# Next window's transpose and projections issued at the end of the attention stage, with a separate transposed-activation tile and new PSUM banks for the attention output

A Trainium2 kernel in raw Bass, reviewed for correctness before it was run.

## The reference

~~~python
import numpy as np
import jax
import jax.numpy as jnp
def _softmax(x, axis=-1):
    return jax.nn.softmax(x, axis=axis)
def _gelu(x):
    return jax.nn.gelu(x, approximate=True)
def _silu(x):
    return jax.nn.silu(x)
def _sigmoid(x):
    return jax.nn.sigmoid(x)
def _layernorm(x, axis=-1, eps=1e-05):
    m = jnp.mean(x, axis=axis, keepdims=True)
    v = jnp.var(x, axis=axis, keepdims=True)
    return (x - m) / jnp.sqrt(v + eps)
def _scatter_add(tgt, idx, src, axis=0):
    return tgt.at[idx].add(src)
def _segment_sum(src, seg, n):
    return jax.ops.segment_sum(src, seg, n)
kernel_name = 'mk_hybrid_d1_jaxref_r8_5d40c2'
def setup_inputs(seed: int=0):
    np.random.seed(seed)
    _w = jnp.asarray
    def _L0_attn_a_setup():
        import jax, jax.numpy as jnp
        import numpy as np
        N_HEAD = 16
        GAMMA_MIN = 0.9
        GAMMA_MAX = 0.999
        GN_EPS = 1e-05
        def _gammas(n_head):
            lo = float(np.log(1.0 - GAMMA_MAX))
            hi = float(np.log(1.0 - GAMMA_MIN))
            return 1.0 - jnp.exp(jnp.linspace(lo, hi, n_head, dtype=jnp.float32))
        key = jax.random.key(seed)
        ks = jax.random.split(key, 5)
        B, T, C = (2, 256, 128)
        scale = 0.02
        return {'x': jax.random.normal(ks[0], (B, T, C), dtype=jnp.float32), 'wq': jax.random.normal(ks[1], (C, C), dtype=jnp.float32) * scale, 'wk': jax.random.normal(ks[2], (C, C), dtype=jnp.float32) * scale, 'wv': jax.random.normal(ks[3], (C, C), dtype=jnp.float32) * scale, 'wo': jax.random.normal(ks[4], (C, C), dtype=jnp.float32) * scale, 'gn_w': jnp.ones((C,), dtype=jnp.float32), 'gn_b': jnp.zeros((C,), dtype=jnp.float32)}
    _L0_attn_a_in = _L0_attn_a_setup()
    def _L0_attn_b_setup():
        import jax, jax.numpy as jnp
        import numpy as np
        B, L, D = (4, 512, 128)
        def hippo_freqs(dim):
            n = np.arange(dim, dtype=np.float32)
            f = np.sqrt(2 * n + 1)
            f = f / f.max()
            return np.exp(-f * np.log(1250)).astype(np.float32)
        def _proj(z):
            mean = z.mean(axis=-1, keepdims=True)
            var = ((z - mean) ** 2).mean(axis=-1, keepdims=True)
            return (z - mean) / (jnp.sqrt(var) + 1e-06)
        key = jax.random.key(seed)
        ks = jax.random.split(key, 8)
        s = 1.0 / np.sqrt(D)
        return {'x': jax.random.normal(ks[0], (B, L, D), dtype=jnp.float32), 'omega': jnp.asarray(hippo_freqs(D)), 'log_gamma': jax.random.normal(ks[1], (D,), dtype=jnp.float32) - 3.0, 'dt': jnp.float32(0.1), 'W_psi': jax.random.uniform(ks[2], (2 * D, D), jnp.float32, -s, s), 'b_psi': jax.random.uniform(ks[3], (2 * D,), jnp.float32, -s, s), 'W_phi': jax.random.uniform(ks[4], (2 * D, D), jnp.float32, -s, s), 'b_phi': jax.random.uniform(ks[5], (2 * D,), jnp.float32, -s, s), 'W_gate': jax.random.uniform(ks[6], (D, D), jnp.float32, -s, s), 'b_gate': jax.random.uniform(ks[7], (D,), jnp.float32, -s, s)}
    _L0_attn_b_in = _L0_attn_b_setup()
    def _L0_ffn_setup():
        import jax, jax.numpy as jnp
        import numpy as np
        from jax import lax
        N_HEADS = 16
        TOP_K = 2
        N_EXPERTS = 8
        def layer_norm(x, w, b, eps=1e-05):
            mu = jnp.mean(x, axis=-1, keepdims=True)
            var = jnp.mean(jnp.square(x - mu), axis=-1, keepdims=True)
            return (x - mu) * lax.rsqrt(var + eps) * w + b
        def attention(x, w_qkv, b_qkv, w_o, b_o):
            B, T, D = x.shape
            dh = D // N_HEADS
            qkv = x @ w_qkv + b_qkv
            q, k, v = jnp.split(qkv, 3, axis=-1)
            q = q.reshape(B, T, N_HEADS, dh)
            k = k.reshape(B, T, N_HEADS, dh)
            v = v.reshape(B, T, N_HEADS, dh)
            scores = jnp.einsum('bqhd,bkhd->bhqk', q, k) / jnp.sqrt(jnp.float32(dh)).astype(x.dtype)
            probs = jax.nn.softmax(scores, axis=-1)
            ctx = jnp.einsum('bhqk,bkhd->bqhd', probs, v).reshape(B, T, D)
            return ctx @ w_o + b_o
        def moe_ff(x, w_gate, w1, b1, w2, b2):
            B, T, D = x.shape
            t = x.reshape(B * T, D)
            probs = jax.nn.softmax(t @ w_gate, axis=-1)
            tw, ti = lax.top_k(probs, TOP_K)
            tw = tw / jnp.sum(tw, axis=-1, keepdims=True)
            out = jnp.zeros_like(t)
            for e in range(N_EXPERTS):
                we = jnp.sum(jnp.where(ti == e, tw, 0.0), axis=-1)
                h = jax.nn.gelu(t @ w1[e] + b1[e]) @ w2[e] + b2[e]
                out = out + we[:, None] * h
            return out.reshape(B, T, D)
        key = jax.random.key(seed)
        ks = jax.random.split(key, 8)
        B, T, D, H, E = (4, 64, 128, 512, 8)
        s = lambda d: 1.0 / np.sqrt(d)
        return {'x': jax.random.normal(ks[0], (B, T, D), jnp.float32), 'ln1_w': jnp.ones((D,), jnp.float32), 'ln1_b': jnp.zeros((D,), jnp.float32), 'ln2_w': jnp.ones((D,), jnp.float32), 'ln2_b': jnp.zeros((D,), jnp.float32), 'w_qkv': jax.random.normal(ks[1], (D, 3 * D), jnp.float32) * s(D), 'b_qkv': jnp.zeros((3 * D,), jnp.float32), 'w_o': jax.random.normal(ks[2], (D, D), jnp.float32) * s(D), 'b_o': jnp.zeros((D,), jnp.float32), 'w_gate': jax.random.normal(ks[3], (D, E), jnp.float32) * s(D), 'w1': jax.random.normal(ks[4], (E, D, H), jnp.float32) * s(D), 'b1': jnp.zeros((E, H), jnp.float32), 'w2': jax.random.normal(ks[5], (E, H, D), jnp.float32) * s(H), 'b2': jnp.zeros((E, D), jnp.float32)}
    _L0_ffn_in = _L0_ffn_setup()
    _d = {'L0_attn_a_x': _L0_attn_a_in['x'], 'L0_attn_a_wq': _L0_attn_a_in['wq'], 'L0_attn_a_wk': _L0_attn_a_in['wk'], 'L0_attn_a_wv': _L0_attn_a_in['wv'], 'L0_attn_a_wo': _L0_attn_a_in['wo'], 'L0_attn_a_gn_w': _L0_attn_a_in['gn_w'], 'L0_attn_a_gn_b': _L0_attn_a_in['gn_b'], 'L0_attn_b_omega': _L0_attn_b_in['omega'], 'L0_attn_b_log_gamma': _L0_attn_b_in['log_gamma'], 'L0_attn_b_dt': _L0_attn_b_in['dt'], 'L0_attn_b_W_psi': _L0_attn_b_in['W_psi'], 'L0_attn_b_b_psi': _L0_attn_b_in['b_psi'], 'L0_attn_b_W_phi': _L0_attn_b_in['W_phi'], 'L0_attn_b_b_phi': _L0_attn_b_in['b_phi'], 'L0_attn_b_W_gate': _L0_attn_b_in['W_gate'], 'L0_attn_b_b_gate': _L0_attn_b_in['b_gate'], 'L0_ffn_ln1_w': _L0_ffn_in['ln1_w'], 'L0_ffn_ln1_b': _L0_ffn_in['ln1_b'], 'L0_ffn_ln2_w': _L0_ffn_in['ln2_w'], 'L0_ffn_ln2_b': _L0_ffn_in['ln2_b'], 'L0_ffn_w_qkv': _L0_ffn_in['w_qkv'], 'L0_ffn_b_qkv': _L0_ffn_in['b_qkv'], 'L0_ffn_w_o': _L0_ffn_in['w_o'], 'L0_ffn_b_o': _L0_ffn_in['b_o'], 'L0_ffn_w_gate': _L0_ffn_in['w_gate'], 'L0_ffn_w1': _L0_ffn_in['w1'], 'L0_ffn_b1': _L0_ffn_in['b1'], 'L0_ffn_w2': _L0_ffn_in['w2'], 'L0_ffn_b2': _L0_ffn_in['b2']}
    _x0 = _d['L0_attn_a_x']
    _d['L0_attn_a_x'] = jax.random.normal(jax.random.fold_in(jax.random.key(seed), 1), (16, 512, 128), dtype=_x0.dtype)
    del _x0
    return _d
def reference(L0_attn_a_x, L0_attn_a_wq, L0_attn_a_wk, L0_attn_a_wv, L0_attn_a_wo, L0_attn_a_gn_w, L0_attn_a_gn_b, L0_attn_b_omega, L0_attn_b_log_gamma, L0_attn_b_dt, L0_attn_b_W_psi, L0_attn_b_b_psi, L0_attn_b_W_phi, L0_attn_b_b_phi, L0_attn_b_W_gate, L0_attn_b_b_gate, L0_ffn_ln1_w, L0_ffn_ln1_b, L0_ffn_ln2_w, L0_ffn_ln2_b, L0_ffn_w_qkv, L0_ffn_b_qkv, L0_ffn_w_o, L0_ffn_b_o, L0_ffn_w_gate, L0_ffn_w1, L0_ffn_b1, L0_ffn_w2, L0_ffn_b2):
    def _L0_attn_a_ref(x, wq, wk, wv, wo, gn_w, gn_b):
        import jax, jax.numpy as jnp
        import numpy as np
        N_HEAD = 16
        GAMMA_MIN = 0.9
        GAMMA_MAX = 0.999
        GN_EPS = 1e-05
        def _gammas(n_head):
            lo = float(np.log(1.0 - GAMMA_MAX))
            hi = float(np.log(1.0 - GAMMA_MIN))
            return 1.0 - jnp.exp(jnp.linspace(lo, hi, n_head, dtype=jnp.float32))
        B, T, C = x.shape
        H = N_HEAD
        d = C // H
        gammas = _gammas(H)
        q = (x @ wq.T).reshape(B, T, H, d).transpose(0, 2, 1, 3)
        k = (x @ wk.T).reshape(B, T, H, d).transpose(0, 2, 1, 3)
        v = (x @ wv.T).reshape(B, T, H, d).transpose(0, 2, 1, 3)
        pos = jnp.arange(T, dtype=jnp.float32)
        dist = pos[:, None] - pos[None, :]
        causal = dist >= 0
        safe_dist = jnp.where(causal, dist, 0.0)
        D = jnp.where(causal, gammas[:, None, None] ** safe_dist, 0.0)
        scores = jnp.einsum('bhid,bhjd->bhij', q, k) * D
        y = jnp.einsum('bhij,bhjd->bhid', scores, v)
        y = y.transpose(0, 2, 1, 3)
        mean = y.mean(axis=(1, 3), keepdims=True)
        var = y.var(axis=(1, 3), keepdims=True)
        y = (y - mean) * jax.lax.rsqrt(var + GN_EPS)
        y = y.reshape(B, T, C) * gn_w + gn_b
        return y @ wo.T
    def _L0_attn_b_ref(x, omega, log_gamma, dt, W_psi, b_psi, W_phi, b_phi, W_gate, b_gate):
        import jax, jax.numpy as jnp
        import numpy as np
        B, L, D = (4, 512, 128)
        def hippo_freqs(dim):
            n = np.arange(dim, dtype=np.float32)
            f = np.sqrt(2 * n + 1)
            f = f / f.max()
            return np.exp(-f * np.log(1250)).astype(np.float32)
        def _proj(z):
            mean = z.mean(axis=-1, keepdims=True)
            var = ((z - mean) ** 2).mean(axis=-1, keepdims=True)
            return (z - mean) / (jnp.sqrt(var) + 1e-06)
        Bn, Ln, Dn = x.shape
        psi_raw = jnp.einsum('bld,ed->ble', x, W_psi) + b_psi
        phi_raw = jnp.einsum('bld,ed->ble', x, W_phi) + b_phi
        psi = jax.lax.complex(psi_raw[..., :Dn], psi_raw[..., Dn:])
        phi = jax.lax.complex(phi_raw[..., :Dn], phi_raw[..., Dn:])
        gate = jax.nn.sigmoid(jnp.einsum('bld,ed->ble', x, W_gate) + b_gate)
        U = gate.astype(psi.dtype) * psi
        dt_abs = jnp.abs(dt)
        lam = jax.lax.complex(-jnp.exp(log_gamma), omega)
        t_axis = jnp.arange(Ln, dtype=jnp.float32)
        kernel = jnp.exp(lam[None, :] * t_axis[:, None].astype(lam.dtype) * dt_abs)
        n_fft = 2 * Ln
        Kf = jnp.fft.fft(kernel, n=n_fft, axis=0)
        Uf = jnp.fft.fft(U, n=n_fft, axis=1)
        H = jnp.fft.ifft(Uf * Kf[None], axis=1)[:, :Ln]
        H_proj = jax.lax.complex(_proj(H.real), _proj(H.imag))
        return (H_proj * jnp.conj(phi)).real
    def _L0_ffn_ref(x, ln1_w, ln1_b, ln2_w, ln2_b, w_qkv, b_qkv, w_o, b_o, w_gate, w1, b1, w2, b2):
        import jax, jax.numpy as jnp
        import numpy as np
        from jax import lax
        N_HEADS = 16
        TOP_K = 2
        N_EXPERTS = 8
        def layer_norm(x, w, b, eps=1e-05):
            mu = jnp.mean(x, axis=-1, keepdims=True)
            var = jnp.mean(jnp.square(x - mu), axis=-1, keepdims=True)
            return (x - mu) * lax.rsqrt(var + eps) * w + b
        def attention(x, w_qkv, b_qkv, w_o, b_o):
            B, T, D = x.shape
            dh = D // N_HEADS
            qkv = x @ w_qkv + b_qkv
            q, k, v = jnp.split(qkv, 3, axis=-1)
            q = q.reshape(B, T, N_HEADS, dh)
            k = k.reshape(B, T, N_HEADS, dh)
            v = v.reshape(B, T, N_HEADS, dh)
            scores = jnp.einsum('bqhd,bkhd->bhqk', q, k) / jnp.sqrt(jnp.float32(dh)).astype(x.dtype)
            probs = jax.nn.softmax(scores, axis=-1)
            ctx = jnp.einsum('bhqk,bkhd->bqhd', probs, v).reshape(B, T, D)
            return ctx @ w_o + b_o
        def moe_ff(x, w_gate, w1, b1, w2, b2):
            B, T, D = x.shape
            t = x.reshape(B * T, D)
            probs = jax.nn.softmax(t @ w_gate, axis=-1)
            tw, ti = lax.top_k(probs, TOP_K)
            tw = tw / jnp.sum(tw, axis=-1, keepdims=True)
            out = jnp.zeros_like(t)
            for e in range(N_EXPERTS):
                we = jnp.sum(jnp.where(ti == e, tw, 0.0), axis=-1)
                h = jax.nn.gelu(t @ w1[e] + b1[e]) @ w2[e] + b2[e]
                out = out + we[:, None] * h
            return out.reshape(B, T, D)
        h = x + attention(layer_norm(x, ln1_w, ln1_b), w_qkv, b_qkv, w_o, b_o)
        return h + moe_ff(layer_norm(h, ln2_w, ln2_b), w_gate, w1, b1, w2, b2)
    x = L0_attn_a_x
    x = x + _L0_attn_a_ref(_layernorm(x, axis=-1), L0_attn_a_wq, L0_attn_a_wk, L0_attn_a_wv, L0_attn_a_wo, L0_attn_a_gn_w, L0_attn_a_gn_b)
    x = x + _L0_ffn_ref(_layernorm(x, axis=-1), L0_ffn_ln1_w, L0_ffn_ln1_b, L0_ffn_ln2_w, L0_ffn_ln2_b, L0_ffn_w_qkv, L0_ffn_b_qkv, L0_ffn_w_o, L0_ffn_b_o, L0_ffn_w_gate, L0_ffn_w1, L0_ffn_b1, L0_ffn_w2, L0_ffn_b2)
    x = x + _L0_attn_b_ref(_layernorm(x, axis=-1), L0_attn_b_omega, L0_attn_b_log_gamma, L0_attn_b_dt, L0_attn_b_W_psi, L0_attn_b_b_psi, L0_attn_b_W_phi, L0_attn_b_b_phi, L0_attn_b_W_gate, L0_attn_b_b_gate)
    x = x + _L0_ffn_ref(_layernorm(x, axis=-1), L0_ffn_ln1_w, L0_ffn_ln1_b, L0_ffn_ln2_w, L0_ffn_ln2_b, L0_ffn_w_qkv, L0_ffn_b_qkv, L0_ffn_w_o, L0_ffn_b_o, L0_ffn_w_gate, L0_ffn_w1, L0_ffn_b1, L0_ffn_w2, L0_ffn_b2)
    return x
_drawn_inputs = setup_inputs
def setup_inputs(seed=0):
    import zlib
    import numpy as np
    out = dict(_drawn_inputs(seed))
    spreads = {'L0_attn_a_gn_w': (1.0, 0.2),
     'L0_attn_a_gn_b': (0.0, 0.1),
     'L0_ffn_ln1_w': (1.0, 0.2),
     'L0_ffn_ln1_b': (0.0, 0.1),
     'L0_ffn_ln2_w': (1.0, 0.2),
     'L0_ffn_ln2_b': (0.0, 0.1),
     'L0_ffn_b_qkv': (0.0, 0.1),
     'L0_ffn_b_o': (0.0, 0.1),
     'L0_ffn_b1': (0.0, 0.1),
     'L0_ffn_b2': (0.0, 0.1)}
    factors = {'L0_attn_b_b_gate': 4.261}
    for name, (base, spread) in spreads.items():
        noise = np.random.default_rng([zlib.crc32(name.encode()), seed]).standard_normal(out[name].shape)
        drawn = base * np.exp(spread * noise) if base else spread * noise
        out[name] = jnp.asarray(drawn.astype(out[name].dtype))
    for name, factor in factors.items():
        out[name] = (out[name] * factor).astype(out[name].dtype)
    return out
~~~

## The kernel before

This version passed the check below.

Parts that the change does not touch are left out, as marked.

~~~python
from contextlib import ExitStack
import numpy as np
import concourse.bass as bass
from concourse import mybir
F32 = mybir.dt.float32
F32R = mybir.dt.float32r
I32 = mybir.dt.int32
U32 = mybir.dt.uint32
ALU = mybir.AluOpType
ACT = mybir.ActivationFunctionType
AX_X = mybir.AxisListType.X
B, T, C = 16, 512, 128
P = 128
TT = T // P
NH = 16
DH = C // NH
G = 4
NG = NH // G
HR = P // G
MAX_ROW = 3 * DH
DEN = DH
NE, NHID = 8, 512
HC = NHID // P
EPS = 1e-5
PROJ_EPS = 1e-6
TINY = 1e-30
SCALE = float(1.0 / np.sqrt(np.float32(DH)))
Q_TERMS = (0, 0, 1)
K_TERMS = (0, 1, 0)
RSQRT_MAGIC = float(0x5F3759DF - (1 << 31))
TWO_PI_HI = 6.28125
TWO_PI_LO = float(2 * np.pi - 6.28125)
ROUND = 12582912.0
REST = P * TT * (TT - 1) // 2
LEAD = 5
def shape_constants():
# ... lines 37 to 55 left out
    return {
# ... lines 57 to 63 left out
        "c_experts": np.tile(np.arange(NE, dtype=np.float32), (P, TT)),
        "c_time": np.tile(np.arange(T, dtype=np.float32), (P, 1)),
    }
class Signal:
    def __init__(self, sem, per):
        self.sem, self.per = sem, per
    def at(self, run, k):
        return run * self.per + k
def build(nc, a, out):
    with ExitStack() as ctx:
        def sb(name, shape, dt=F32):
            return ctx.enter_context(nc.sbuf_tensor(name, shape, dt))
# ... lines 76 to 98 left out
        b2 = sb("b2", [NE, P])
        w_psi = sb("w_psi", [P, 2 * P])
        w_sgate = sb("w_sgate", [P, P])
        w_phi = sb("w_phi", [P, 2 * P])
        b_psi = sb("b_psi", [P, 2])
        nb_sgate = sb("nb_sgate", [P, 1])
# ... lines 105 to 110 left out
        h = sb("h", [P, 2, TT, C])
        aT = sb("aT", [P, T])
        with nc.sbuf_tensor("qk_hi", [P, 2, T], F32R) as qk_hi, nc.sbuf_tensor("qk_lo", [P, 2, T], F32R) as qk_lo:
            pass
        r_behind = sb("r_behind", [P, 2, G, REST])
        spare = r_behind[:].rearrange("p a g q -> p (a g q)")
        val = sb("val", [P, TT * NH * (DH + 1) + HR])
# ... lines 118 to 124 left out
        rden = sb("rden", [P, TT, G])
        ctxt = z
        ctxT = aT
        stat = sb("stat", [P, 8, 6])
        mv = sb("mv", [P, 8, 2])
        small = sb("small", [P, 8, 8])
        gn = sb("gn", [P, 6, NG])
        zn = probs[:, 0, 0, :].rearrange("p (t c) -> p t c", t=TT)
        hid = sb("hid", [P, 2, HC, T])
        tn = hid[:, 1, 2, :].rearrange("p (t c) -> p t c", t=TT)
        tT = hid[:, 1, 3, :]
        m_stat = sb("m_stat", [P, TT, 6])
        m_mv = sb("m_mv", [P, TT, 2])
        m_small = sb("m_small", [P, 3, TT])
        t_hi = sb("t_hi", [P, T], F32R)
        t_lo = sb("t_lo", [P, T], F32R)
        logits = sb("logits", [P, TT, NE])
        top = sb("top", [P, TT, 8])
        top_i = sb("top_i", [P, TT, 8], U32)
        top_f = sb("top_f", [P, TT, 8])
        gw = sb("gw", [P, 4, TT])
        hot = sb("hot", [P, 2, TT, NE])
        we = sb("we", [P, TT, NE])
        weT = sb("weT", [NE, T])
        def spare_tile(k):
            return spare[:, k * T:(k + 1) * T]
        z_next = spare_tile(REST * 2 * G // T - 1).rearrange("p (t c) -> p t c", t=TT)
        U = [spare_tile(i) for i in range(2)]
        rot = [spare_tile(2 + i) for i in range(2)]
        tmp = [spare_tile(4 + i) for i in range(2)]
        W = [spare_tile(6 + i) for i in range(2)]
        sig = qk_f[:, 0, :]
        phi = probs[:, 0, 0:2, :].rearrange("p a t -> p (a t)").rearrange("p (t e) -> p t e", t=TT)
        Hn = probs[:, 1, 0:2, :].rearrange("p a (t c) -> p a t c", t=TT)
        bank = [ctx.enter_context(nc.psum_tensor(f"bank{i}", [P, T], F32)) for i in range(8)]
        MAX_BANKS = (0, 1, 6)
        S_BANKS = (2, 3, 5)
        X_BANK = 4
        QM_BANK = TURN_BANK = 7
        R_BANKS = 4
        O_BANK, H_BANK = 5, 6
        sems = []
        def sem(name):
            s = ctx.enter_context(nc.semaphore(name))
            return s
        loaded = sem("loaded")
        setup_step = sem("setup_step")
        setup_act = sem("setup_act")
        signals = {}
        def signal(name, per):
            s = sem(name)
            sems.append(s)
            signals[name] = Signal(s, per)
            return signals[name]
        x_in = [sem("x_in"), sem("x1_in")]
        x_next = sem("x_next")
        sems.extend(x_in + [x_next])
        stored_it = sem("stored_it")
        sems.append(stored_it)
        vec_step = sem("vec_step")
        sems.append(vec_step)
        normed = signal("normed", 1)
        normT = signal("normT", 1)
        aT_ready = signal("aT_ready", 1)
        qkv_ready = signal("qkv_ready", 3)
        qk_biased = signal("qk_biased", 2)
        q_hi = signal("q_hi", 1)
# ... lines 192 to 216 left out
        a_ctx = signal("a_ctx", NG)
        a_ctxT = signal("a_ctxT", 1)
        a_ctxT_kept = signal("a_ctxT_kept", 1)
        a_proj = signal("a_proj", 1)
        a_z = signal("a_z", 1)
        a_zb = signal("a_zb", 1)
        a_h = signal("a_h", 1)
        a_xh = signal("a_xh", 1)
        m_normed = signal("m_normed", 1)
# ... lines 226 to 249 left out
        with nc.Block() as block:
            loads = []
            @block.sync
            def _(sp):
                def load(dst, src):
                    loads.append(1)
                    sp.dma_start(dst, src).then_inc(loaded, 16)
                load(ident[:], a["c_identity"])
                load(hid[:, 0, :, :].rearrange("p c t -> p (c t)"), a["c_spread"])
# ... lines 259 to 291 left out
                for g in range(G):
# ... lines 293 to 296 left out
                    load(gn_b[rows, :], a["L0_attn_a_gn_b"][g])
                sp.wait_ge(loaded, 16 * len(loads))
            n_loads = len(loads)
            @block.vector
# ... lines 301 to 354 left out
        FRONT_OF_RET = (0, 2)
        FRONT_OF_ATT = (1, 3, 4, 5)
# ... lines 357 to 364 left out
        CELLS = {"ret": 7 + NH + 5, "att": 4 + G + 1 + NG * TT + 3, "scan": 9, "moe": 6 + 3 * (NE - 1) + 2}
        WINDOWS = ((("ret", 0), ("att", 0)), (("ret", 1), ("att", 1)),
# ... lines 367 to 371 left out
        RET_BESIDE = [1, 0, 1, 1, 1, 1, 1] + [1, 1, 0, 0, 0, 1, 1, 0, 0, 0, 1, 1, 0, 0, 0, 0] + [1, 1, 1, 3, 0]
        SCAN_BESIDE = [1, 0, 2, 1, 2, 3, 2, 1, 3]
        ATT_BESIDE = {"ret": [3, 1, 1, 1, 1, 1, 1, 2], "scan": [3, 2, 2, 2, 2, 1, 1, 1]}
        def beside(window):
            other = WINDOWS[window][0][0]
            counts = (RET_BESIDE if other == "ret" else SCAN_BESIDE) + ATT_BESIDE[other]
            cells = CELLS[other] + CELLS["att"]
            assert sum(counts) == CELLS["moe"]
            return counts + [0] * (cells - len(counts))
        def interleave(lane1, lane2, window, first):
            for count in beside(window):
# ... lines 383 to 386 left out
        def both_lanes(stage, moe, first):
            for window in range(len(WINDOWS)):
                lane1 = (cell for kind, n in WINDOWS[window] for cell in stage(kind, n))
                m = moe_of(window, first)
                interleave(lane1, moe(*m) if m else iter(()), window, first)
        def newton_rsqrt(dve, link, v, tmp1, y):
            link(dve.tensor_scalar(y.bitcast(I32), v.bitcast(I32), 1, None, ALU.logical_shift_right))
            link(dve.tensor_scalar(y.bitcast(I32), y.bitcast(I32), -1.0, RSQRT_MAGIC, ALU.mult, ALU.add))
            for _ in range(3):
                link(dve.tensor_tensor(tmp1, y, y, ALU.mult))
                link(dve.scalar_tensor_tensor(tmp1, tmp1, 0.5, v, ALU.mult, ALU.mult))
                link(dve.scalar_tensor_tensor(y, tmp1, -1.5, y, ALU.add, ALU.mult))
        def layer_norm(dve, link, dst, src, st, means, tiny, dst2=None):
            for t in range(TT):
                last = dve.bn_stats(st[:, t, :], src[:, t, :])
            link(last)
            for t in range(TT):
                last = dve.bn_aggr(means[:, t, :], st[:, t, :])
            link(last)
            n = 2 * TT if dst2 is not None else TT
            v, tmp1, y = tiny[:, 0, 0:n], tiny[:, 1, 0:n], tiny[:, 2, 0:n]
            last = dve.tensor_scalar(v[:, 0:TT], means[:, 0:TT, 1], EPS, None, ALU.add)
            if dst2 is not None:
                last = dve.tensor_scalar(v[:, TT:n], means[:, 0:TT, 1], 1.0 + EPS, EPS * EPS, ALU.mult, ALU.add)
            link(last)
            newton_rsqrt(dve, link, v, tmp1, y)
            results = []
            for k, to in ((1, dst2), (0, dst)) if dst2 is not None else ((0, dst),):
                for t in range(TT):
                    last = dve.tensor_scalar(to[:, t, :], src[:, t, :], means[:, t, 0:1],
                                             y[:, TT * k + t:TT * k + t + 1], ALU.subtract, ALU.mult)
                results.append(last)
            return results if dst2 is not None else last
        def tensor_program(pe, first, only_moe=None):
            def transposes(dst, src):
                for t in range(TT):
                    last = pe.transpose(dst[:, t * P:(t + 1) * P], src[:, t, :], ident[:])
                return last
            def heads_kept(m, n_groups):
                pe.wait_ge(q_kept.sem, q_kept.at(m, n_groups))
                pe.wait_ge(k_kept.sem, k_kept.at(m, n_groups))
                pe.wait_ge(k_kept_v.sem, keys_before(m) + (n_groups if m in FRONT_OF_RET else 1))
            def spread_heads(m, t):
                behind = t - (2 if m in FRONT_OF_RET else 1)
                if behind >= 0:
                    heads_kept(m, behind + 1)
                for side in range(2):
                    dst = bank[spread_bank(m, t, side)]
                    pe.matmul(dst[:], spread[:, 2 * side, t, :], qk_hi[:, side, :], start=True, stop=False)
                    pe.matmul(dst[:], spread[:, 2 * side + 1, t, :], qk_lo[:, side, :],
                              start=False, stop=True).then_inc(spread_ready.sem, 1)
            def front(m, w):
                yield
                if m or first:
                    pe.wait_ge(normed.sem, m + int(first))
                transposes(bank[0], z_next if m in FRONT_OF_RET else zn).then_inc(normT.sem, 1)
                yield
                pe.wait_ge(aT_ready.sem, aT_ready.at(m, 1))
                if m == FRONT_OF_RET[1]:
                    pe.wait_ge(a_h.sem, a_h.at(0, 1))
                for i in range(2):
                    pe.matmul(bank[1 + i][:], w[:, i, :], aT[:], start=True, stop=True).then_inc(qkv_ready.sem, 1)
                for t in range(TT):
                    last = pe.matmul(bank[3][:, t * P:(t + 1) * P], aT[:, t * P:(t + 1) * P],
                                     w[:, 2, :], start=True, stop=True)
                last.then_inc(qkv_ready.sem, 1)
                yield
                pe.wait_ge(q_split.sem, q_split.at(m, 1))
                pe.wait_ge(k_split.sem, k_split.at(m, 1))
                spread_heads(m, 0)
                yield
            def values(kt, head):
                at = (kt * NH + head) * (DH + 1)
                return val[:, at:at + HR]
            def retention(n):
                m = FRONT_OF_RET[n]
                yield from front(m, w_ret)
                for t in range(1, NG):
                    spread_heads(m, t)
                    yield
                pe.wait_ge(v_ready.sem, v_ready.at(m, 1))
                heads_kept(m, NG)
                def scores_bank(u):
                    back = u - R_BANKS
                    if back >= 0:
                        if back % 3 == 0:
                            pe.wait_ge(r_diag.sem, r_diag.at(n, back // 3 + 1))
                        else:
                            pe.wait_ge(r_rest.sem, r_rest.at(n, 2 * (back // 3) + back % 3))
                    return bank[u % R_BANKS]
                def head_scores(head):
                    def product(dst, kt, queries):
                        return pe.matmul(dst, Km[:, head, P * kt:P * (kt + 1)], Qs[:, head // G, queries],
                                         start=True, stop=True)
                    dst = scores_bank(3 * head)
                    for kt in range(TT):
# ... lines 483 to 516 left out
                pe.matmul(bank[0][:, 0:2 * NG], average[:], mv[:, 0:NG, :].rearrange("p t s -> p (t s)"),
                          start=True, stop=True).then_inc(gn_mean.sem, 1)
                yield
                pe.wait_ge(gn_local.sem, gn_local.at(n, 2))
                pe.matmul(bank[1][:, 0:NG], average[:], gn[:, 2, :], start=True, stop=True).then_inc(gn_mean.sem, 1)
                yield
                yield
# ... lines 524 to 530 left out
            def attention(n):
                m = FRONT_OF_ATT[n]
                yield from front(m, w_qkv)
                def scores_for_max(head, qt):
# ... lines 535 to 539 left out
                    pe.matmul(max_bank(i)[:], Qs[:, head // G, P * qt:P * (qt + 1)],
                              Km[:, head, :], start=True, stop=True).then_inc(a_scores.sem, 1)
                def queries_with_max(t):
                    pe.wait_ge(a_max.sem, a_max.at(n, TT * G * (t + 1)))
                    if t:
                        pe.wait_ge(a_qm_kept.sem, a_qm_kept.at(n, t))
                    if t >= 2:
                        pe.wait_ge(a_ctx.sem, a_ctx.at(n, t - 1))
                    pe.matmul(bank[QM_BANK][:], spread[:, 0, t, :], qk_hi[:, 0, :], start=True, stop=False)
                    pe.matmul(bank[QM_BANK][:], spread[:, 1, t, :], qk_lo[:, 0, :], start=False, stop=False)
                    for qt in range(TT):
# ... lines 551 to 587 left out
                yield
                for step in range(NG * TT):
                    t, kt = step // TT, step % TT
                    if kt == 0:
                        pe.wait_ge(a_qm_kept.sem, a_qm_kept.at(n, t + 1))
                    for g in range(G):
                        i = step * G + g
                        if i >= len(S_BANKS):
                            pe.wait_ge(a_exp.sem, a_exp.at(n, i + 1 - len(S_BANKS)))
                        pe.matmul(bank[S_BANKS[i % 3]][:], Km[:, G * t + g, P * kt:P * (kt + 1)],
                                  Qs[:, t, :], start=True, stop=True).then_inc(a_scoresT.sem, 1)
                        if step + LEAD < NH:
                            scores_for_max(step + LEAD, g)
                        if g == 1 and step:
                            sum_values(step - 1)
                        if g == 1 and kt == TT - 1 and t + 1 < NG:
                            queries_with_max(t + 1)
                    if kt == 1 and t:
                        turn_out(t - 1)
                    yield
                sum_values(NG * TT - 1)
                turn_out(NG - 1)
                yield
                pe.wait_ge(a_ctx.sem, a_ctx.at(n, NG))
                transposes(bank[0], ctxt).then_inc(a_ctxT.sem, 1)
                yield
                pe.wait_ge(a_ctxT_kept.sem, a_ctxT_kept.at(n, 1))
                for tt in range(TT):
                    last = pe.matmul(bank[1][:, P * tt:P * (tt + 1)], ctxT[:, P * tt:P * (tt + 1)],
                                     w_o[:], start=True, stop=True)
                last.then_inc(a_proj.sem, 1)
                yield
            def scan(n):
                yield
                pe.wait_ge(s_normed.sem, s_normed.at(n, 1))
                transposes(bank[0], z_next).then_inc(s_normT.sem, 1)
                yield
                pe.wait_ge(s_aT.sem, s_aT.at(n, 1))
                pe.wait_ge(a_h.sem, a_h.at(1 + n, 1))
                pe.matmul(bank[3][:], w_sgate[:], aT[:], start=True, stop=True).then_inc(s_proj.sem, 1)
                for i in range(2):
                    pe.matmul(bank[1 + i][:], w_psi[:, P * i:P * (i + 1)], aT[:],
                              start=True, stop=True).then_inc(s_proj.sem, 1)
                yield
                pe.wait_ge(s_u.sem, s_u.at(n, 2))
                for tt in range(TT):
                    last = pe.matmul(bank[1 + tt // 2][:, 2 * P * (tt % 2):2 * P * (tt % 2 + 1)],
                                     aT[:, P * tt:P * (tt + 1)], w_phi[:], start=True, stop=True)
                last.then_inc(s_phi.sem, 1)
                yield
                yield
                yield
                for i in range(2):
                    pe.wait_ge(s_h.sem, s_h.at(n, i + 1))
                    for tt in range(TT):
                        last = pe.transpose(bank[3 + i][:, P * tt:P * (tt + 1)],
                                            U[i][:, P * tt:P * (tt + 1)], ident[:])
                    last.then_inc(s_hT.sem, 1)
                yield
                yield
                yield
            def experts_stage(r, s, layer):
                def hidden(e):
                    for c in range(HC):
                        i = e * HC + c
                        if i >= 2:
                            pe.wait_ge(m_gelu.sem, m_gelu.at(r, i - 1))
                        cols = slice(P * c, P * (c + 1))
                        dst = bank[H_BANK + i % 2]
                        pe.matmul(dst[:], w1_hi[:, e, cols], t_hi[:], start=True, stop=False)
                        pe.matmul(dst[:], w1_hi[:, e, cols], t_lo[:], start=False, stop=False)
                        pe.matmul(dst[:], w1_lo[:, e, cols], t_hi[:], start=False,
                                  stop=True).then_inc(m_hid.sem, 1)
                yield
                pe.wait_ge(m_normed.sem, m_normed.at(r, 1))
                transposes(bank[O_BANK], tn).then_inc(m_normT.sem, 1)
                yield
                pe.wait_ge(m_tT.sem, m_tT.at(r, 1))
                for tt in range(TT):
                    last = pe.matmul(bank[O_BANK][:, NE * tt:NE * (tt + 1)], tT[:, P * tt:P * (tt + 1)],
                                     w_gate[:], start=True, stop=True)
                last.then_inc(m_logits.sem, 1)
                yield
# ... lines 671 to 673 left out
                pe.wait_ge(m_we.sem, m_we.at(r, 1))
                for tt in range(TT):
                    last = pe.transpose(bank[O_BANK][0:NE, P * tt:P * (tt + 1)], we[:, tt, :], ident[:])
                last.then_inc(m_weT.sem, 1)
                yield
                pe.wait_ge(m_weT_kept.sem, m_weT_kept.at(r, 1))
                for tt in range(TT):
                    last = pe.matmul(bank[O_BANK][:, P * tt:P * (tt + 1)], weT[:, P * tt:P * (tt + 1)],
                                     b2[:], start=True, stop=True)
                last.then_inc(m_bias.sem, 1)
                yield
                def output(e, half):
                    if half == 0:
                        pe.wait_ge(m_gelu.sem, m_gelu.at(r, HC * (e + 1)))
                        pe.wait_ge(m_acc.sem, m_acc.at(r, e + 1))
                    for tt in range(TT // 2 * half, TT // 2 * (half + 1)):
                        for c in range(HC):
                            last = pe.matmul(bank[O_BANK][:, P * tt:P * (tt + 1)],
                                             hid[:, e % 2, c, P * tt:P * (tt + 1)],
                                             w2[:, e * HC + c, :], start=(c == 0), stop=(c == HC - 1))
                    if half == 1:
# ... lines 695 to 699 left out
                        output(e - 1, half)
                        yield
                for half in range(2):
                    output(NE - 1, half)
                    yield
            if only_moe:
                for _ in experts_stage(*only_moe):
                    pass
            else:
                both_lanes(lambda kind, n: {"ret": retention, "att": attention, "scan": scan}[kind](n),
                           experts_stage, first)
        def scalar_program(act, first, only_moe=None):
            def keep_heads(m, t):
                act.wait_ge(spread_ready.sem, spread_ready.at(m, 2 * t + 1))
                act.copy(Qs[:, t, :], bank[spread_bank(m, t, 0)][:]).then_inc(q_kept.sem, 1)
                act.wait_ge(spread_ready.sem, spread_ready.at(m, 2 * t + 2))
                for g in range(0, G // 2 if keys_shared(m, t) else G):
                    rows = slice(HR * g, HR * (g + 1))
                    last = act.activation(Km[rows, G * t + g, :], bank[spread_bank(m, t, 1)][rows, :],
                                          ACT.Identity, bias=ones_row[rows, :])
                last.then_inc(k_kept.sem, 1)
            def front(m, n):
                yield
                act.wait_ge(normT.sem, normT.at(m, 1))
                if m in FRONT_OF_RET:
                    act.copy(aT[:], bank[0][:]).then_inc(aT_ready.sem, 1)
                else:
                    act.activation(aT[:], bank[0][:], ACT.Identity,
                                   bias=ln_wb[:, 1:2], scale=ln_wb[:, 0:1]).then_inc(aT_ready.sem, 1)
                yield
                if m not in FRONT_OF_RET:
                    for i in range(2):
                        act.wait_ge(qkv_ready.sem, qkv_ready.at(m, i + 1))
                        act.activation(qk_f[:, i, :], bank[1 + i][:], ACT.Identity,
                                       bias=b_qk[:, i:i + 1]).then_inc(qk_biased.sem, 1)
                yield
                keep_heads(m, 0)
                yield
            def retention(n):
                m = FRONT_OF_RET[n]
                yield from front(m, n)
                for t in range(1, NG):
                    keep_heads(m, t)
                    yield
                def keep(t):
                    act.wait_ge(r_summed.sem, r_summed.at(n, t + 1))
                    act.copy(head_out[:, t, :], bank[X_BANK][:]).then_inc(r_kept.sem, 1)
                for head in range(NH):
                    t, g = head // G, head % G
                    if g == 0 and t >= 2:
                        keep(t - 2)
                    for j in range(2):
                        u = 3 * head + 1 + j
                        act.wait_ge(r_scores.sem, r_scores.at(n, u + 1))
                        act.copy(r_behind[:, t % 2, g, (T - P) * j:(T - P) * (j + 1)],
                                 bank[u % R_BANKS][:, 0:T - P]).then_inc(r_rest.sem, 1)
                    yield
# ... lines 757 to 763 left out
            def attention(n):
                m = FRONT_OF_ATT[n]
                yield from front(m, n)
                def keep_queries(t):
                    act.wait_ge(a_qm.sem, a_qm.at(n, t + 1))
                    act.copy(Qs[:, t, :], bank[QM_BANK][:]).then_inc(a_qm_kept.sem, 1)
                def keep_sums(t):
                    act.wait_ge(a_pv.sem, a_pv.at(n, TT * (t + 1)))
                    act.copy(head_out[:, t, :], bank[X_BANK][:]).then_inc(a_kept.sem, 1)
                for t in range(G):
                    if t + 1 < NG:
                        keep_heads(m, t + 1)
                    yield
                keep_queries(0)
                yield
                for step in range(NG * TT):
                    t, kt = step // TT, step % TT
                    for g in range(G):
                        i = step * G + g
                        act.wait_ge(a_scoresT.sem, a_scoresT.at(n, i + 1))
                        if g == 0 and step >= 2:
                            act.wait_ge(a_pv.sem, a_pv.at(n, step - 1))
                        act.activation(probs[:, step % 2, g, :], bank[S_BANKS[i % 3]][:],
                                       ACT.Exp, scale=SCALE).then_inc(a_exp.sem, 1)
                        if g == 1 and kt == TT - 1 and t + 1 < NG:
                            keep_queries(t + 1)
                    if kt == 0 and t:
                        keep_sums(t - 1)
                    yield
                keep_sums(NG - 1)
                yield
                act.wait_ge(a_ctxT.sem, a_ctxT.at(n, 1))
                act.copy(ctxT[:], bank[0][:]).then_inc(a_ctxT_kept.sem, 1)
                yield
                yield
            def scan(n):
                yield
                act.wait_ge(s_normT.sem, s_normT.at(n, 1))
                act.copy(aT[:], bank[0][:]).then_inc(s_aT.sem, 1)
                yield
                act.wait_ge(s_proj.sem, s_proj.at(n, 1))
                act.activation(sig, bank[3][:], ACT.Exp, bias=nb_sgate[:], scale=-1.0).then_inc(s_gexp.sem, 1)
                yield
                for _ in range(6):
                    yield
            def experts_stage(r, s, layer):
                yield
                act.wait_ge(m_normT.sem, m_normT.at(r, 1))
                act.activation(tT, bank[O_BANK][:], ACT.Identity,
                               bias=ln_wb[:, 3:4], scale=ln_wb[:, 2:3]).then_inc(m_tT.sem, 1)
                yield
                yield
                act.wait_ge(m_gap.sem, m_gap.at(r, 1))
                act.activation(gw[:, 1, :], gw[:, 0, :], ACT.Exp).then_inc(m_gap_exp.sem, 1)
                for e in range(NE):
                    for c in range(HC):
                        i = e * HC + c
                        act.wait_ge(m_hid.sem, m_hid.at(r, i + 1))
                        if c == 0 and e >= 2:
                            act.wait_ge(m_out.sem, m_out.at(r, e - 1))
# ... lines 824 to 830 left out
            if only_moe:
                for _ in experts_stage(*only_moe):
                    pass
            else:
                both_lanes(lambda kind, n: {"ret": retention, "att": attention, "scan": scan}[kind](n),
                           experts_stage, first)
        def vector_program(dve, first, final=False, only_moe=None):
# ... lines 838 to 849 left out
            def norm_ahead(window):
                kind, s = WINDOWS[window][0]
                if kind == "ret":
                    dve.wait_ge(x_in[s], 16)
                else:
                    dve.wait_ge(m_acc.sem, m_acc.at(moe_of(1 + s, first)[0], NE + 1))
                done = normed if kind == "ret" else s_normed
                layer_norm(dve, link, z_next, x[:, s], stat, mv, small).then_inc(done.sem, 1)
            def front(m, s):
                if m not in FRONT_OF_RET:
                    twice, once = layer_norm(dve, link, z, x[:, s], stat, mv, small, zn)
                    twice.then_inc(normed.sem, 1)
# ... lines 862 to 866 left out
                for i in range(2):
                    if m in FRONT_OF_RET:
                        dve.wait_ge(qkv_ready.sem, qkv_ready.at(m, i + 1))
                        link(dve.tensor_tensor(qk_f[:, i, :], bank[1 + i][:], qk_decay[:, i, :], ALU.mult))
                    else:
# ... lines 872 to 875 left out
                    else:
                        link(high)
                        dve.tensor_tensor(qk_lo[:, 1, :], qk_f[:, 1, :], qk_hi[:, 1, :].bitcast(F32),
                                          ALU.subtract).then_inc(k_split.sem, 1)
                dve.wait_ge(qkv_ready.sem, qkv_ready.at(m, 3))
                src = bank[3][:].rearrange("p (t h d) -> p t h d", t=TT, h=NH)
                if m in FRONT_OF_RET:
                    dve.tensor_copy(val_heads[:, :, :, 0:DH], src).then_inc(v_ready.sem, 1)
                else:
                    for t in range(TT):
# ... lines 886 to 937 left out
            def attention(n):
                m, s = FRONT_OF_ATT[n], n % 2
                yield from front(m, s)
                def maxima(head):
                    t, g = head // G, head % G
                    if g == 0 and t >= 2:
                        dve.wait_ge(a_qm.sem, a_qm.at(n, t - 1))
                    for qt in range(TT):
# ... lines 946 to 948 left out
                        dve.tensor_reduce(neg_max[:, t % 2, qt, col:col + 1], max_bank(i)[:],
                                          AX_X, ALU.max, negate=True).then_inc(a_max.sem, 1)
                def normalise(t):
                    dve.wait_ge(a_outT.sem, a_outT.at(n, t + 1))
                    if t:
                        dve.wait_ge(a_ctx.sem, a_ctx.at(n, t))
                    else:
                        dve.wait_ge(a_zb.sem, a_zb.at(n, 1))
                    src = bank[TURN_BANK][:].rearrange("p (q g r) -> p q g r", q=TT, g=G)
                    link(dve.reciprocal(rden[:], src[:, :, :, DEN]))
                    dst = ctxt[:, :, C // NG * t:C // NG * (t + 1)].rearrange("p q (g d) -> p q g d", g=G)
                    dve.tensor_tensor(dst, src[:, :, :, 0:DH], rden[:].unsqueeze(3).broadcast_to([P, TT, G, DH]),
                                      ALU.mult).then_inc(a_ctx.sem, 1)
                for head in range(LEAD):
                    maxima(head)
                    yield
                for step in range(NG * TT):
                    t, kt = step // TT, step % TT
                    if step + LEAD < NH:
                        maxima(step + LEAD)
                    if kt == 1 and t:
                        normalise(t - 1)
                    if step + LEAD == NH and n + 1 < len(WINDOWS):
                        norm_ahead(n + 1)
                    elif step + LEAD == NH and not final:
                        dve.wait_ge(x_next, 16)
                        link(layer_norm(dve, link, z_next, x[:, 0], stat, mv, small))
                    yield
                normalise(NG - 1)
                yield
                yield
                dve.wait_ge(a_proj.sem, a_proj.at(n, 1))
                hf = h[:, s].rearrange("p t c -> p (t c)")
                dve.tensor_tensor(hf, bank[1][:], hf, ALU.add).then_inc(a_h.sem, 1)
                yield
            def scan(n):
                xs = x[:, n]
                yield
                yield
                dve.wait_ge(s_gexp.sem, s_gexp.at(n, 1))
                link(dve.tensor_scalar(sig, sig, 1.0, None, ALU.add))
                link(dve.reciprocal(sig, sig))
                for i in range(2):
                    dve.wait_ge(s_proj.sem, s_proj.at(n, 2 + i))
                    dve.scalar_tensor_tensor(U[i], bank[1 + i][:], b_psi[:, i:i + 1], sig,
                                             ALU.add, ALU.mult).then_inc(s_u.sem, 1)
                dve.wait_ge(s_u.sem, s_u.at(n, 2))
                yield
                dve.tensor_tensor(tmp[0], U[0], cos_t[:], ALU.mult)
                dve.tensor_tensor(tmp[1], U[1], sin_t[:], ALU.mult)
                dve.tensor_tensor(W[0], U[1], cos_t[:], ALU.mult)
                link(dve.tensor_tensor(W[1], U[0], sin_t[:], ALU.mult))
                dve.tensor_tensor(rot[0], tmp[0], tmp[1], ALU.add)
                link(dve.tensor_tensor(rot[1], W[0], W[1], ALU.subtract))
                yield
# ... lines 1004 to 1046 left out
            def experts_stage(r, s, layer):
                if not (layer == 1 and s == 1):
                    dve.wait_ge(a_h.sem, a_h.at(s + 2 * layer, 1))
                layer_norm(dve, link, tn, h[:, s], m_stat, m_mv, m_small).then_inc(m_normed.sem, 1)
                yield
# ... lines 1052 to 1109 left out
        def pool_program(pool, first, only_moe=None):
# ... lines 1111 to 1120 left out
            for n in range(4):
# ... lines 1122 to 1129 left out
                split_queries(FRONT_OF_ATT[n])
                pool.wait_ge(a_h.sem, a_h.at(n, 1))
                pool.tensor_tensor(x[:, s], x[:, s], h[:, s], ALU.add).then_inc(a_xh.sem, 1)
        def sync_program(sp, pair, first, final):
# ... lines 1134 to 1143 left out
            sp.dma_start(tokens(out, 2 * pair), x[:, 0]).then_inc(stored_it, 16)
            sp.wait_ge(stored_it, 16 if first else 32)
            if not final:
                sp.dma_start(x[:, 0], tokens(a["x"], 2 * pair + 2)).then_inc(x_next, 16)
# ... lines 1148 to 1192 left out
_TRANSPOSED = ("L0_attn_a_wq", "L0_attn_a_wk", "L0_attn_a_wv", "L0_attn_a_wo",
               "L0_attn_b_W_psi", "L0_attn_b_W_phi", "L0_attn_b_W_gate")
def kernel(**inputs):
# ... lines 1196 to 1213 left out
    aps = {name: nc.dram_tensor("in_" + name, v.shape, F32, kind="ExternalInput").ap()
           for name, v in arrays.items()}
    out = nc.dram_tensor("out", (B, T, C), F32, kind="ExternalOutput").ap()
# ... lines 1217 to 1220 left out
~~~

## The change

The change fills the tensor engine's idle time at the end of each attention stage. Before the last head group is turned and normalised, the engine already transposes the next window's normalised tokens, and right after the context transposes it runs that window's input projections, for the second retention and for both scans. The transposed tokens go to a new tile, `aT_next`, carved out of `r_behind`. The context transpose and output projection move to banks 5 and 6, so banks 0 to 3 are free for the early work and the waits on `a_h` can go.

~~~diff
--- before.py
+++ after.py
@@ -148,8 +148,9 @@
         weT = sb("weT", [NE, T])
         def spare_tile(k):
             return spare[:, k * T:(k + 1) * T]
         z_next = spare_tile(REST * 2 * G // T - 1).rearrange("p (t c) -> p t c", t=TT)
+        aT_next = spare_tile(REST * 2 * G // T - 2)
         U = [spare_tile(i) for i in range(2)]
         rot = [spare_tile(2 + i) for i in range(2)]
         tmp = [spare_tile(4 + i) for i in range(2)]
         W = [spare_tile(6 + i) for i in range(2)]
@@ -160,8 +161,9 @@
         MAX_BANKS = (0, 1, 6)
         S_BANKS = (2, 3, 5)
         X_BANK = 4
         QM_BANK = TURN_BANK = 7
+        CTX_BANK, PROJ_BANK = 5, 6
         R_BANKS = 4
         O_BANK, H_BANK = 5, 6
         sems = []
         def sem(name):
@@ -434,23 +436,44 @@
                     dst = bank[spread_bank(m, t, side)]
                     pe.matmul(dst[:], spread[:, 2 * side, t, :], qk_hi[:, side, :], start=True, stop=False)
                     pe.matmul(dst[:], spread[:, 2 * side + 1, t, :], qk_lo[:, side, :],
                               start=False, stop=True).then_inc(spread_ready.sem, 1)
-            def front(m, w):
-                yield
+            def turn(m):
                 if m or first:
                     pe.wait_ge(normed.sem, m + int(first))
                 transposes(bank[0], z_next if m in FRONT_OF_RET else zn).then_inc(normT.sem, 1)
-                yield
+            def project(m, w):
                 pe.wait_ge(aT_ready.sem, aT_ready.at(m, 1))
-                if m == FRONT_OF_RET[1]:
-                    pe.wait_ge(a_h.sem, a_h.at(0, 1))
+                src = aT_next if m in FRONT_OF_RET else aT
                 for i in range(2):
-                    pe.matmul(bank[1 + i][:], w[:, i, :], aT[:], start=True, stop=True).then_inc(qkv_ready.sem, 1)
+                    pe.matmul(bank[1 + i][:], w[:, i, :], src[:], start=True, stop=True).then_inc(qkv_ready.sem, 1)
                 for t in range(TT):
-                    last = pe.matmul(bank[3][:, t * P:(t + 1) * P], aT[:, t * P:(t + 1) * P],
+                    last = pe.matmul(bank[3][:, t * P:(t + 1) * P], src[:, t * P:(t + 1) * P],
                                      w[:, 2, :], start=True, stop=True)
                 last.then_inc(qkv_ready.sem, 1)
+            def scan_turn(n):
+                pe.wait_ge(s_normed.sem, s_normed.at(n, 1))
+                transposes(bank[0], z_next).then_inc(s_normT.sem, 1)
+            def scan_project(n):
+                pe.wait_ge(s_aT.sem, s_aT.at(n, 1))
+                pe.matmul(bank[3][:], w_sgate[:], aT_next[:], start=True, stop=True).then_inc(s_proj.sem, 1)
+                for i in range(2):
+                    pe.matmul(bank[1 + i][:], w_psi[:, P * i:P * (i + 1)], aT_next[:],
+                              start=True, stop=True).then_inc(s_proj.sem, 1)
+            def start_next(n, part):
+                if n + 1 < len(WINDOWS):
+                    kind, run = WINDOWS[n + 1][0]
+                    if kind == "ret":
+                        turn(FRONT_OF_RET[run]) if part == 0 else project(FRONT_OF_RET[run], w_ret)
+                    else:
+                        scan_turn(run) if part == 0 else scan_project(run)
+            def front(m, w):
+                yield
+                if m != FRONT_OF_RET[1]:
+                    turn(m)
+                yield
+                if m != FRONT_OF_RET[1]:
+                    project(m, w)
                 yield
                 pe.wait_ge(q_split.sem, q_split.at(m, 1))
                 pe.wait_ge(k_split.sem, k_split.at(m, 1))
                 spread_heads(m, 0)
@@ -605,35 +628,29 @@
                     if kt == 1 and t:
                         turn_out(t - 1)
                     yield
                 sum_values(NG * TT - 1)
+                start_next(n, 0)
                 turn_out(NG - 1)
                 yield
                 pe.wait_ge(a_ctx.sem, a_ctx.at(n, NG))
-                transposes(bank[0], ctxt).then_inc(a_ctxT.sem, 1)
+                transposes(bank[CTX_BANK], ctxt).then_inc(a_ctxT.sem, 1)
+                start_next(n, 1)
                 yield
                 pe.wait_ge(a_ctxT_kept.sem, a_ctxT_kept.at(n, 1))
                 for tt in range(TT):
-                    last = pe.matmul(bank[1][:, P * tt:P * (tt + 1)], ctxT[:, P * tt:P * (tt + 1)],
+                    last = pe.matmul(bank[PROJ_BANK][:, P * tt:P * (tt + 1)], ctxT[:, P * tt:P * (tt + 1)],
                                      w_o[:], start=True, stop=True)
                 last.then_inc(a_proj.sem, 1)
                 yield
             def scan(n):
                 yield
-                pe.wait_ge(s_normed.sem, s_normed.at(n, 1))
-                transposes(bank[0], z_next).then_inc(s_normT.sem, 1)
-                yield
-                pe.wait_ge(s_aT.sem, s_aT.at(n, 1))
-                pe.wait_ge(a_h.sem, a_h.at(1 + n, 1))
-                pe.matmul(bank[3][:], w_sgate[:], aT[:], start=True, stop=True).then_inc(s_proj.sem, 1)
-                for i in range(2):
-                    pe.matmul(bank[1 + i][:], w_psi[:, P * i:P * (i + 1)], aT[:],
-                              start=True, stop=True).then_inc(s_proj.sem, 1)
+                yield
                 yield
                 pe.wait_ge(s_u.sem, s_u.at(n, 2))
                 for tt in range(TT):
                     last = pe.matmul(bank[1 + tt // 2][:, 2 * P * (tt % 2):2 * P * (tt % 2 + 1)],
-                                     aT[:, P * tt:P * (tt + 1)], w_phi[:], start=True, stop=True)
+                                     aT_next[:, P * tt:P * (tt + 1)], w_phi[:], start=True, stop=True)
                 last.then_inc(s_phi.sem, 1)
                 yield
                 yield
                 yield
@@ -717,14 +734,21 @@
                     rows = slice(HR * g, HR * (g + 1))
                     last = act.activation(Km[rows, G * t + g, :], bank[spread_bank(m, t, 1)][rows, :],
                                           ACT.Identity, bias=ones_row[rows, :])
                 last.then_inc(k_kept.sem, 1)
+            def keep_turned(kind, run):
+                if kind == "ret":
+                    turned, k, kept = normT.sem, normT.at(FRONT_OF_RET[run], 1), aT_ready
+                else:
+                    turned, k, kept = s_normT.sem, s_normT.at(run, 1), s_aT
+                act.wait_ge(turned, k)
+                act.copy(aT_next[:], bank[0][:]).then_inc(kept.sem, 1)
             def front(m, n):
                 yield
-                act.wait_ge(normT.sem, normT.at(m, 1))
-                if m in FRONT_OF_RET:
-                    act.copy(aT[:], bank[0][:]).then_inc(aT_ready.sem, 1)
-                else:
+                if m == 0:
+                    keep_turned("ret", 0)
+                elif m not in FRONT_OF_RET:
+                    act.wait_ge(normT.sem, normT.at(m, 1))
                     act.activation(aT[:], bank[0][:], ACT.Identity,
                                    bias=ln_wb[:, 1:2], scale=ln_wb[:, 0:1]).then_inc(aT_ready.sem, 1)
                 yield
                 if m not in FRONT_OF_RET:
@@ -790,17 +814,17 @@
                     if kt == 0 and t:
                         keep_sums(t - 1)
                     yield
                 keep_sums(NG - 1)
+                if n + 1 < len(WINDOWS):
+                    keep_turned(*WINDOWS[n + 1][0])
                 yield
                 act.wait_ge(a_ctxT.sem, a_ctxT.at(n, 1))
-                act.copy(ctxT[:], bank[0][:]).then_inc(a_ctxT_kept.sem, 1)
+                act.copy(ctxT[:], bank[CTX_BANK][:]).then_inc(a_ctxT_kept.sem, 1)
                 yield
                 yield
             def scan(n):
                 yield
-                act.wait_ge(s_normT.sem, s_normT.at(n, 1))
-                act.copy(aT[:], bank[0][:]).then_inc(s_aT.sem, 1)
                 yield
                 act.wait_ge(s_proj.sem, s_proj.at(n, 1))
                 act.activation(sig, bank[3][:], ACT.Exp, bias=nb_sgate[:], scale=-1.0).then_inc(s_gexp.sem, 1)
                 yield
@@ -978,9 +1002,9 @@
                 yield
                 yield
                 dve.wait_ge(a_proj.sem, a_proj.at(n, 1))
                 hf = h[:, s].rearrange("p t c -> p (t c)")
-                dve.tensor_tensor(hf, bank[1][:], hf, ALU.add).then_inc(a_h.sem, 1)
+                dve.tensor_tensor(hf, bank[PROJ_BANK][:], hf, ALU.add).then_inc(a_h.sem, 1)
                 yield
             def scan(n):
                 xs = x[:, n]
                 yield
~~~

## The check

The check is the build for the chip, then a run in the instruction-level simulator with its race detector on. The run must end, and the outputs must be finite and agree with the reference within bounds. The ways it can end:

A. it passes
B. a data race: two accesses to the same memory (SBUF, PSUM or DRAM) that nothing orders, a PSUM bank conflict among them
C. a semaphore race: a wait that different increments can meet, or an increment or clear that is not ordered with a wait and can change what the wait sees
D. deadlock or hang: instructions wait on each other for ever, whether the build finds the cycle, the simulator stops, or the run times out
E. NaN or inf turns up in an output or on the way
F. wrong values: finite, but they differ from the reference by more than the check allows
G. a read of memory that was never written or still holds another tile's data, or an access out of bounds
H. the build refuses the kernel: no space, an operand or instruction that the hardware rules do not allow, or a check of the builder such as low-precision accumulation
I. the chip stops the program with an error

## The review, before the run

**`aT_next` (greatest risk, aliased SBUF).** `REST * 2 * G // T` is 768·8/512 = 12, so `z_next` is spare tile 11 and `aT_next` is tile 10, elements 5120–5631.
- `U`, `rot`, `tmp` and `W` end at tile 7. The reused `qk_hi`/`qk_lo` space covers tiles 0–3. Neither reaches tile 10.
- Tile 10 overlaps `r_behind[:, 1, 2, 512:768]` and `r_behind[:, 1, 3, 0:256]`, which ScalarE writes at heads 6 and 7. Those writes wait for `r_scores`, which TensorE raises after `project` has read the tile.
- In the other direction, ScalarE fills the tile only after `normT` or `s_normT`. TensorE raises these after its last retention reads of `r_behind`, or after the previous scan's `w_phi` product.
- During a scan the tile must survive until `w_phi`, and no visible write touches it. Scan lines 1004–1046 are hidden; this is the place that deserves the least trust.

**Bank 0.** The early transposes come after `sum_values(NG * TT - 1)`. The last maximum read was covered by `a_max.at(n, 64)` in `queries_with_max(3)`. The reader is `keep_turned`, and `project` waits for its increment.

**Banks 1, 2, 3.** Bank 1 is a maximum bank and is free by the same wait. Banks 2 and 3 hold scores. The last sum needs all four heads' probabilities of step 15, so TensorE has seen all 64 `a_exp`. The old reader of bank 1, the `hf` addition, now reads bank 6, so dropping `a_h` exposes nothing there.

**Bank 5 (`CTX_BANK`, also `O_BANK`).** Its last score, i=62, is consumed before the last sum. ScalarE's copy raises `a_ctxT_kept`, which TensorE awaits before the output projection. The window's expert cells all end within attention's first eight cells, and the next expert transpose comes later.

**Bank 6 (`PROJ_BANK`, also `H_BANK`).** VectorE reads it for `a_h`. The next write is an expert `hidden`, behind `m_normed`. VectorE raises that after `dve.wait_ge(a_h.sem, a_h.at(s + 2 * layer, 1))`. The case that skips the wait belongs to the previous pair. The old code overwrote bank 1 at front 0 without an `a_h` wait, so pairs were already separated.

**Accumulation flags.** The Trainium skill's PSUM page says a first matmul clears written bits over its whole bank, in the 32-partition quadrants it writes. Here the column slices are complete single products and no group is open in banks 0–3, 5 or 6.

**Counts.** `normT` and `aT_ready` rise in front order 0,1,2,3,4,5; front 2 merely moves into attention 0. `turn(2)` waits for `2 + first`, matching front 1 plus `norm_ahead(1)`, plus front 0 when first. `qkv_ready` still gains three per front. The scan semaphores keep one `s_normT`, one `s_aT` and three `s_proj` per scan. Each producer stays on one engine.

**Cells.** The TensorE scan prefix keeps three yields, the ScalarE scan nine and each front four, so the interleave is unchanged.

**Deadlock.**
- TensorE's wait for `normed`/`s_normed` is met by `norm_ahead` at step 11, which VectorE passes before `normalise(3)`.
- ScalarE does `keep_sums(3)` before `keep_turned`, and TensorE issues the turn before `turn_out(3)`, so neither blocks the other.
- `project` needs only `keep_turned`, which comes before ScalarE's wait on `a_ctxT`.

**Lost transitive order.** `s_proj` no longer implies `a_h`. `sig` overwrites `qk_f`, whose Pool reads finished before `q_split`, seen by TensorE. `U` overwrites `qk_hi`, whose reads precede `s_proj` on TensorE. The `w_phi` product and the spread products wait for later VectorE work, which implies `a_h`.

**Values, shapes, dtypes.** `aT_next` is fp32 `[P, 512]`, fully written before use, and the matmuls are the same as before. `aT` still serves `ctxT` and the attention fronts. No allocation was added.

Chances: A 88%, B 5%, C 1%, D 2%, E 0.5%, F 2%, G 0.5%, H 0.7%, I 0.3%.

Forecast: A

## The result

The version passed the check.

## Which parts matter

Each of these was run through the same check:

- the change without its part at lines 616 to 630 (from `last = pe.matmul(bank[1][:, P * tt:P * (tt + 1)], ctxT[:, P * tt:P * (`) of the kernel before: failed with a data race ("PsumBankConflict: PSUM bank conflict (core 0): PE WRITE(bank3) and the earlier Activation READ(bank3) both use PSUM bank 3, partitions 0-31, and nothing orders them: the earlier instruction is Activation instruction #325 and engine PE is only synchronized with Activation instructions through #324. Two engines may not access one 2048-byte PSUM bank within the same 32-partition quadrant at the same time, reads included and whether or not their bytes overlap (here partitions 0-127 on Activation and 0-127 on PE): the bank is one single-ported RAM per partiti")

## Why

The early work is safe in PSUM because each bank it takes over has finished its old use by a wait TensorE has already passed.

**Banks 0 to 3.**
- The early `transposes(bank[0], ...)` and the projections come after `sum_values(NG * TT - 1)`.
- The last row maximum of banks 0, 1 and 6 is covered by `a_max.at(n, TT * G * (t + 1))` in `queries_with_max(3)`.
- Banks 2 and 3 last held scores i=63 and i=61. The last sum uses the probabilities made from them. The wait inside `sum_values` is left out, so this link is inferred.

**Bank 3 within a scan.**
- The changed scan writes the gate projection once, in `scan_project`.
- ScalarE reads it in `act.activation(sig, bank[3][:], ACT.Exp, ...)` and raises `s_gexp`. VectorE waits for that before raising `s_u`.
- TensorE passes `pe.wait_ge(s_u.sem, s_u.at(n, 2))` before the scan's transposes reuse bank 3.

The run with lines 616 to 630 left as they were tests this region. It kept two things from the old code: the output projection in `bank[1]` and the scan's own turn and projections. `start_next` then issues the gate projection once, and the old scan code issues it again. The second write waits for `s_normed`, `s_aT` and `a_h`, and none of these follows the `Exp`. The check reported "PE WRITE(bank3) and the earlier Activation READ(bank3)" with "nothing orders them". The repeated gate projection fits that pair. Instruction #325 is not counted out here, so the match is an inference.

**Bank 1 against `PROJ_BANK`.** The next window's projection now fills `bank[1]` before the output projection is issued. Leaving TensorE's output projection there, with `hf` already reading `PROJ_BANK`, would overwrite the next window's projection, and VectorE would read the wrong bank for `hf`. That slip was part of the run above, but the run stopped on bank 3, so it is not shown by itself (not run alone).

**`CTX_BANK` and `PROJ_BANK`.**
- ScalarE's copy out of bank 5 raises `a_ctxT_kept`, which TensorE awaits before the output projection.
- VectorE reads bank 6 after `a_proj` and raises `a_h`. The next expert stage's `m_normed` follows a wait on `a_h`, with one excepted case.
- In the printed schedule, the expert cells beside an attention stage end within its first eight cells.

**`aT_next`.**
- It is spare tile 10 of 12. `U`, `rot`, `tmp` and `W` use tiles 0 to 7, and `z_next` is tile 11.
- It needs its own storage because `ctxT = aT`. After the early turn, ScalarE copies the context into `ctxT`, but the scan's `w_phi` product still needs the tokens several cells later. Keeping them in `aT` would feed that product the context (not run).
- In the printed code, retention's ScalarE copies into tile 10 wait for `r_scores`, which TensorE raises after `project` in its own order.

**Deadlock.** In ScalarE's order, `keep_turned` stands before the wait on `a_ctxT`. In TensorE's order, the context transposes stand before `start_next(n, 1)`, which waits for `keep_turned`'s increment. `keep_turned` waits only for the earlier turn, so these waits form no cycle.

The scan lines 1004–1046 are left out, so only the passing run speaks for them, and no run shows which of the other parts of the change are individually needed.

## On a chip

The pass leaves open whether the earlier issue saves any time on a chip, since no timing is shown. The Trainium skill's PSUM page says hardware does not arbitrate bank conflicts but raises an error and may return wrong data, so on a chip the same semaphore order is all that protects the reused banks. How near the numbers come to the check's bounds is not shown.

## The review in hindsight

The forecast of A was right. The deciding step was to go through each newly used bank and find what orders its readers: `a_max` and the last sum for the old readers of the maximum and score banks, and `a_ctxT_kept` for the new reader of bank 5 and `a_h` for that of bank 6. The tile arithmetic, 768·8/512 = 12 with `aT_next` at tile 10, narrowed the aliasing question to the left-out scan lines.

One gap concerns the hazard the partial run exposed. The review followed banks 1, 2 and 3 up to the early writes, but did not spell out what protects bank 3 afterwards, between the gate's `Exp` and the scan's later transposes. The chain is visible: `s_gexp`, then `s_u`, then TensorE's wait on `s_u`. The review counted "three `s_proj` per scan", which does show that the projection is issued only once.

A smaller slip is that tile 10 is said to be written at heads 6 and 7. With `t % 2` as the index, heads 14 and 15 write it too. The conclusion is unaffected, because those heads also come after `project`.

## What to carry to other kernels

When a producer step is moved into an earlier stage, check that the old place no longer issues it: a second issue rewrites a PSUM bank that its consumer may still be reading, and the repeated step's waits need not cover that reader. For each bank the moved step takes over, find the wait that covers the last access on every other engine, since the Trainium skill's PSUM page counts reads as well as writes as conflicts within one bank and quadrant.
